# A change to a kernel

A Trainium2 kernel in Tile. Each change is traced through the code before it is run; then its result is given, and at the end why.

## The inputs

From the reference program:

~~~python
kernel_name = 'mk_gnn_resnorm_d4_gnn_r8_2e389d'
~~~

The reference program's inputs, by name, type and shape:

~~~text
x: float32 [12500, 32]
src: int32 [200000]
dst: int32 [200000]
edge_attr_10: float32 [200000, 10]
edge_attr_3: float32 [200000, 3]
edge_attr_5: float32 [200000, 5]
edge_weight: float32 [200000]
edge_weight1: float32 [200000, 1]
L0_gnn_W: float32 [6, 8, 8]
L1_gnn_lambda_max: float32 [1]
L1_gnn_cheb_W: float32 [96, 32]
L1_gnn_cheb_b: float32 [32]
L1_gnn_gat_W_src: float32 [32, 32]
L1_gnn_gat_b_src: float32 [32]
L1_gnn_gat_W_dst: float32 [32, 32]
L1_gnn_gat_b_dst: float32 [32]
L1_gnn_gat_attn: float32 [1, 32]
L2_gnn_W1: float32 [10, 16]
L2_gnn_W2: float32 [16, 896]
~~~

## The kernel

This version passes the check below. Parts that the changes do not touch are left out, as marked.

~~~python
# ... lines 1 to 5 stand in the diff
from concourse.bass import ds
from concourse.masks import make_identity
from concourse._compat import with_exitstack
F32 = mybir.dt.float32
I32 = mybir.dt.int32
I16 = mybir.dt.int16
BF16 = mybir.dt.bfloat16
AF = mybir.ActivationFunctionType
ALU = mybir.AluOpType
AX = mybir.AxisListType
PSUM = bass.MemoryType.PSUM
DRAM = bass.MemoryType.DRAM
PE = mybir.EngineType.PE
DVE = mybir.EngineType.DVE
P = 128
N, E, D, M = 12500, 200000, 32, 8
NB = -(-N // P)
NP = NB * P
TAIL = N - (NB - 1) * P
U, GT = 4, 4
C = U * GT
NTICK = -(-E // (C * P))
NT = NTICK * C
NG = NTICK * GT
EP = NT * P
W = 2
NBW = NB + W
ST, DC, CH, PITCH, BF = 68, 6144, 3072, 13, 46
SA, KT = 10, 16
# ... lines 35 to 42 left out
class Graph:
    def __init__(self, ctx, tc, a):
        nc = self.nc = tc.nc
        self.tc, self.a = tc, a
        const = ctx.enter_context(tc.tile_pool(name="const", bufs=1))
        self.ident = const.tile([P, P], F32, name="ident")
        make_identity(nc, self.ident)
        self.identb = const.tile([P, P], BF16, name="identb")
        nc.vector.tensor_copy(self.identb, self.ident)
# ... lines 52 to 56 left out
        self.pw = const.tile([P, W], F32, name="pw")
        nc.gpsimd.iota(self.pw, pattern=[[P, W]], base=0, channel_multiplier=1,
                       allow_small_or_imprecise_dtypes=True)
        self.dstf = const.tile([P, NG, U], F32, name="dstf")
        self.b0 = const.tile([P, NG], F32, name="b0")
        self.bcur = const.tile([P, NG], F32, name="bcur")
        self.bi = const.tile([1, NG], I32, name="bi")
# ... lines 64 to 66 left out
        with tc.tile_pool(name="pre", bufs=1) as pre, \
                tc.tile_pool(name="preps", bufs=2, space=PSUM) as pps:
# ... lines 69 to 87 left out
            for k, o in ((0, self.b0), (1, span)):
                bc = pps.tile([P, NG], F32, name="bc")
                for c in range(4):
                    nc.tensor.matmul(bc[:, c * K:(c + 1) * K],
                                     mm[:, k * 4 + c:k * 4 + c + 1].to_broadcast([K, P]),
                                     self.ident[:K, :K], start=True, stop=True)
                nc.vector.tensor_copy(o, bc)
            widest = pre.tile([P, 1], F32, name="widest")
            nc.vector.tensor_reduce(widest, span, AX.X, ALU.max)
# ... lines 97 to 102 left out
    def over_edges(self, name, gathers, tiles, body, engines=(DVE,), before=None, dt=F32, unroll=2,
# ... lines 104 to 106 left out
        width, tdt = gathers[0].shape[1], gathers[0].dtype
        nc.vector.tensor_copy(self.bcur, self.b0)
        with tc.tile_pool(name=f"{name}_pipe", bufs=1) as pool, \
                tc.tile_pool(name=f"{name}_oh", bufs=ohbufs) as ohp, tc.For_i(0, self.rounds, 1):
            self.begin(self.bcur, before)
            nc.vector.tensor_scalar(self.bcur, self.bcur, float(W), float(NB), op0=ALU.add,
                                    op1=ALU.min)
            def load(pipe, s):
                idx = pipe.intermediate_tile([P, ng, C], I32, name="idx")
                nc.sync.dma_start(idx, a["ends"][ds(s, 1), :, 0:ng, :].rearrange("o p n c -> p (o n) c"))
                return idx
            def gather(pipe, s, idx):
                g = pipe.intermediate_tile([P, C, ng, width], tdt, name="g")
                for c in range(C):
                    for k, table in enumerate(gathers):
                        nc.gpsimd.indirect_dma_start(
                            out=g[:, c, k, :], out_offset=None, in_=table[:, :],
                            in_offset=bass.IndirectOffsetOnAxis(ap=idx[:, k, c:c + 1], axis=0))
                got = [g]
                for k, (shape, source) in enumerate(tiles):
                    t = pipe.intermediate_tile(shape, source(0).dtype, name=f"in{k}")
                    nc.sync.dma_start(t, source(s))
                    got.append(t)
                return tuple(got)
            def compute(pipe, s, got):
                g, *rest = got if isinstance(got, tuple) else (got,)
                def block(q, engines=engines):
                    return nc.values_load(self.bi[0:1, ds(s * GT + q, 1)], engines=engines,
                                          min_val=0, max_val=NB)
                def onehot(q):
                    return self.onehot(ohp, s * GT + q, dt)
                body(s, g, rest, block, onehot)
            tc.For_i_pipelined([load, gather, compute], 0, NTICK, 1, pool=pool, unroll=unroll,
                               staged_num_bufs=bufs)
    def begin(self, b, before=None):
        nc = self.nc
        nc.vector.tensor_copy(self.bi, b[0:1, :])
        nc.vector.scalar_tensor_tensor(
            self.rel, b[:, :, None].to_broadcast([P, NG, U]), -float(P), self.dstf,
# ... lines 146 to 152 stand in the diff
            src = one.tile([P, NT], I32, name="src")
            nc.sync.dma_start(src, a["src_col"])
# ... lines 155 to 162 stand in the diff
                if t >= NTICK:
# ... lines 164 to 174 stand in the diff
                    nc.sync.dma_start(i, source(t))
                    got.append(i)
                state[t] = got
    def block(self, k, after=(), engines=(DVE,)):
        with ExitStack() as stack:
            for i in after:
                stack.enter_context(self.tc.issue_after(i.ins))
            return self.nc.values_load(self.bi[0:1, ds(k, 1)], engines=engines, min_val=0, max_val=NB)
    def onehot(self, pool, k, dt):
        oh = pool.tile([P, U, W * P], dt, name="oh")
        for u in range(U):
            self.nc.vector.tensor_scalar(oh[:, u, :], self.iota if dt is F32 else self.iotab,
                                         self.relf[:, ds(k * U + u, 1)], None, op0=ALU.is_equal)
        return oh
    def add_to_nodes(self, psum, acc, b, oh, feat, width):
        nc = self.nc
        ps = psum.tile([P, W, width], F32, name="ps")
        for h in range(W):
            for u in range(U):
                nc.tensor.matmul(ps[:, h, :], oh[:, u, h * P:(h + 1) * P], feat(u),
                                 start=(u == 0), stop=(u == U - 1))
        to = acc[:, ds(b, W), 0:width]
        return nc.vector.tensor_tensor(to, to, ps, op=ALU.add)
class Counts:
    def __init__(self, ctx, tc, a, gr, dram):
        self.nc, self.tc, self.a, self.gr = tc.nc, tc, a, gr
        self.matrix = dram.tile([NP, 1 << PITCH], BF16, name="matrix")
        self.keyrow = dram.tile([NTICK, C * P], F32, name="keyrow")
        const = ctx.enter_context(tc.tile_pool(name="counts", bufs=1))
        self.flag = const.tile([1, 1], F32, name="flag")
        self.flagi = const.tile([1, 2], I32, name="flagi")
    def order(self, row16):
        nc, tc, a = self.nc, self.tc, self.a
        with tc.tile_pool(name="row", bufs=1) as rp, \
                tc.tile_pool(name="rowps", bufs=1, space=PSUM) as rps:
            dst = rp.tile([NTICK, C, P], I32, name="dst")
            nc.scalar.dma_start(dst.rearrange("s c e -> s (c e)"), a["dst_row"])
            src = rp.tile([NTICK, C, P], I32, name="src")
            nc.scalar.dma_start(src.rearrange("s c e -> s (c e)"), a["src_row"])
            r16 = rp.tile([NTICK, C * P], I16, name="r16")
            nc.vector.tensor_copy(r16, dst.rearrange("s c e -> s (c e)"))
            nc.scalar.dma_start(row16[:, :], r16)
            mn = rp.tile([NTICK, C], F32, name="mn")
            mx = rp.tile([NTICK, C], F32, name="mx")
            nc.vector.tensor_reduce(mn, dst, AX.X, ALU.min)
            nc.vector.tensor_reduce(mx, dst, AX.X, ALU.max)
            key = rp.tile([NTICK, C * P], I32, name="key")
            nc.vector.tensor_single_scalar(key, dst.rearrange("s c e -> s (c e)"), KEY - 1,
                                           op=ALU.bitwise_and)
            keyf = rp.tile([NTICK, C * P], F32, name="keyf")
            nc.vector.scalar_tensor_tensor(keyf, src.rearrange("s c e -> s (c e)"), float(KEY), key,
                                           op0=ALU.mult, op1=ALU.add)
            nc.scalar.dma_start(self.keyrow[:, :], keyf)
            nx = rp.tile([NTICK, 2 * C], F32, name="nx")
            nc.vector.memset(nx, 1.0e9)
            nc.vector.tensor_copy(nx[:, 0:C], mn)
            nc.sync.dma_start(nx[0:NTICK - 1, C:], mn[1:NTICK, :])
            mxn = rp.tile([NTICK, C], F32, name="mxn")
# ... lines 233 to 238 left out
            of = rp.tile([NTICK, 5], F32, name="of")
# ... lines 240 to 261 left out
            sums = rp.tile([NTICK, 1], F32, name="sums")
# ... lines 263 to 265 left out
            ps = rps.tile([1, 1], F32, name="ps")
# ... lines 267 to 272 left out
    def clear(self, s, zero):
        self.nc.scalar.dma_start(self.matrix[ds(s * P, P), 0:DC], zero)
    def build(self):
        nc, tc, a, gr = self.nc, self.tc, self.a, self.gr
        T0, T1 = SA * C, ST * C
        with tc.tile_pool(name="cnt", bufs=1) as one, tc.tile_pool(name="cntw", bufs=2) as work, \
                tc.tile_pool(name="cntps", bufs=1, space=PSUM) as psum:
            val = one.tile([P, T1], BF16, name="val")
            nc.vector.memset(val, 0.0)
            with tc.If(self.simple() > 0):
                src = one.tile([P, T1], I32, name="src")
# ... lines 284 to 290 left out
                at = one.tile([P, T1], I32, name="at")
# ... lines 292 to 311 left out
                def place(eq, others, tiles, sp):
# ... lines 313 to 326 left out
                    to = work.tile([P, k], I32, name=f"to{others}")
# ... lines 328 to 337 left out
                last = []
                for b in range((T1 - T0) // KT):
                    t = T0 + b * KT
                    row = work.tile([P, KT + 2, P], F32, name="row")
# ... lines 342 to 354 left out
                    for k in range(KT):
# ... lines 356 to 359 left out
                        else:
                            last = [i]
# ... lines 362 to 388 left out
            ps = psum.tile([1, P], F32, name="ps")
# ... lines 390 to 396 left out
def split3(nc, pool, name, y, shape, y3=None):
    *outer, n = shape
    if y3 is None:
        y3 = pool.tile([P, *outer, 3, n], BF16, name=f"{name}3")
    r = pool.tile([P, *outer, n], F32, name=f"{name}r")
    nc.scalar.copy(y3[:, :, 0, :], y)
    nc.vector.tensor_tensor(r, y, y3[:, :, 0, :], op=ALU.subtract)
    nc.scalar.copy(y3[:, :, 1, :], r)
    nc.vector.tensor_tensor(y3[:, :, 2, :], r, y3[:, :, 1, :], op=ALU.subtract)
    return y3
def layernorm(tc, x, add):
    nc = tc.nc
    with tc.tile_pool(name="ln", bufs=1) as pool:
# ... lines 410 to 426 left out
    to = table.rearrange("(b p) d -> p b d", p=P)
# ... lines 428 to 431 left out
def kernel_body(ctx: ExitStack, tc: tile.TileContext, a: dict, out: bass.AP):
    nc = tc.nc
    gr = Graph(ctx, tc, a)
    ident = gr.ident
    node = ctx.enter_context(tc.tile_pool(name="node", bufs=1))
    dram = ctx.enter_context(tc.tile_pool(name="tables", bufs=1, space=DRAM))
    tables = [dram.tile([NP, D], F32, name=f"table{k}") for k in range(2)]
# ... lines 439 to 441 left out
    counts = Counts(ctx, tc, a, gr, dram)
# ... lines 443 to 445 left out
    half = NB // 2
# ... lines 447 to 452 left out
    with tc.tile_pool(name="l0a", bufs=1) as outer:
        acc = outer.tile([P, NB, D + 1], F32, name="acc")
        with tc.tile_pool(name="l0", bufs=1) as one, tc.tile_pool(name="l0w", bufs=2) as work:
# ... lines 456 to 468 left out
                    ft = work.tile([P, C, F0], F32, name="ft")
# ... lines 470 to 552 left out
                src = one.tile([P, (NTICK - ST) * C], I32, name="src")
# ... lines 554 to 580 left out
                        pt = psum.tile([P, per, D], F32, name="pt", tag="ps")
# ... lines 582 to 602 left out
                        oh = ohp.tile([P, U, W * P], BF16, name="oh")
# ... lines 604 to 617 left out
                acc3 = one.tile([P, NBW, 3 * D], F32, name="acc3")
# ... lines 619 to 626 left out
    with tc.tile_pool(name="l1", bufs=1) as one, ExitStack() as after:
# ... lines 628 to 647 left out
        with tc.tile_pool(name="cheb", bufs=1) as cp:
            X = cp.tile([P, NB, 3 * D], F32, name="X")
# ... lines 650 to 652 left out
            for layer in range(2):
# ... lines 654 to 668 left out
                with tc.tile_pool(name=f"mm{layer}", bufs=3) as work, \
                        tc.tile_pool(name=f"mmps{layer}", bufs=2, space=PSUM) as psum:
                    for b in range(0, NB, 4):
                        n = min(4, NB - b)
                        pt = psum.tile([3 * D, 4, P], F32, name="pt")
# ... lines 674 to 677 left out
                        po = psum.tile([P, 4, D], F32, name="po")
# ... lines 679 to 683 left out
        att = after.enter_context(tc.tile_pool(name="att", bufs=1))
        fd3 = att.tile([P, NBW, 3, D], BF16, name="fd3")
        nc.vector.memset(fd3[:, NB:, :, :], 0.0)
        with tc.tile_pool(name="gmm", bufs=3) as work, \
                tc.tile_pool(name="gmmps", bufs=2, space=PSUM) as psum:
# ... lines 689 to 692 left out
                pt = psum.tile([D, 4, P], F32, name="pt")
# ... lines 694 to 697 left out
                po = psum.tile([P, 4, 2, D], F32, name="po")
# ... lines 699 to 708 left out
        acc3 = att.tile([P, NBW, 3 * (D + 1)], F32, name="acc3")
        nc.vector.memset(acc3, 0.0)
        ncol = att.tile([P, NG, W], F32, name="ncol")
        ncolf = ncol.rearrange("p g w -> p (g w)")
        sel = att.tile([3 * C, C, P], BF16, name="sel")
        with tc.tile_pool(name="selp", bufs=1) as sp:
# ... lines 715 to 718 left out
        def before(bcur):
# ... lines 720 to 722 left out
        def attend(name, over, deep):
            with tc.tile_pool(name=f"{name}w", bufs=2) as work, \
                    tc.tile_pool(name=f"{name}o", bufs=deep) as keep, \
                    tc.tile_pool(name=f"{name}pr", bufs=2, space=PSUM) as psr, \
                    tc.tile_pool(name=f"{name}pp", bufs=1, space=PSUM) as psp:
                last = []
                def prep(s, gx, row):
                    oht = keep.tile([P, GT, W, U * P], BF16, name="oht")
                    pf = work.tile([P, C, 3, D], F32, name="pf", bufs=1)
                    for q in range(GT):
                        for w in range(W):
                            i = nc.vector.tensor_scalar(
                                oht[:, q, w, :], row[:, q * U * P:(q + 1) * U * P],
                                ncolf[:, ds((s * GT + q) * W + w, 1)], None, op0=ALU.is_equal)
                        b = gr.block(s * GT + q, [i, *last], (PE,))
                        ps = psp.tile([P, U, 3 * D], F32, name="pf")
                        for u in range(U):
                            for w in range(W):
                                i = nc.tensor.matmul(
                                    ps[:, u, :], oht[:, q, w, u * P:(u + 1) * P],
                                    fd3[:, ds(b + w, 1)].rearrange("p o k d -> p (o k d)"),
                                    start=(w == 0), stop=(w == W - 1))
                        last[:] = [i] if isinstance(s, int) or q < GT - 1 else []
                        nc.scalar.copy(pf[:, q * U:(q + 1) * U],
                                       ps.rearrange("p u (k d) -> p u k d", k=3))
                    z = work.tile([P, C, D], F32, name="z", bufs=1)
                    nc.vector.tensor_tensor(z, pf[:, :, 0, :], pf[:, :, 1, :], op=ALU.add)
                    nc.vector.tensor_tensor(z, z, pf[:, :, 2, :], op=ALU.add)
                    nc.vector.tensor_tensor(z, z, gx, op=ALU.add)
                    nc.vector.scalar_tensor_tensor(z, z, 0.2, z, op0=ALU.mult, op1=ALU.max)
                    nc.vector.tensor_tensor(z, z, attn[:, None, :].to_broadcast([P, C, D]), op=ALU.mult)
                    lg = keep.tile([P, 1, C], F32, name="lg")
                    nc.vector.tensor_reduce(lg[:, 0, :], z, AX.X, ALU.add)
                    l3 = split3(nc, work, "l", lg, (1, C))
                    pt = psp.tile([3 * C, P], BF16, name="pt")
                    nc.tensor.transpose(pt, l3.rearrange("p o k c -> p (o k c)"), gr.identb)
                    lt = work.tile([3 * C, P], BF16, name="lt")
                    nc.scalar.copy(lt, pt)
                    return gx, oht, lg, lt
                def main(s, gx, oht, lg, lt):
                    mo = work.tile([P, GT * W, 1], F32, name="mo")
                    mw = work.tile([P, GT * W, 1], F32, name="mw")
                    for q in range(GT):
                        pr = psr.tile([P, U * P], F32, name="pr")
                        for u in range(U):
                            i = nc.tensor.matmul(pr[:, u * P:(u + 1) * P], sel[:, q * U + u, :], lt,
                                                 start=True, stop=True)
                        pen = work.tile([P, W, U * P], BF16, name="pen")
                        nc.scalar.activation(pen, oht[:, q], AF.Copy, scale=-LOW, bias=LOW)
                        b = gr.block(s * GT + q, [i])
                        here = mx[:, ds(b, W)]
                        nc.vector.tensor_copy(mo[:, q * W:(q + 1) * W, 0], here)
                        for w in range(W):
                            k = q * W + w
                            junk = work.tile([P, U * P], BF16, name="junk")
                            nc.vector.tensor_tensor_reduce(junk, pen[:, w, :], pr, 1.0, mo[:, k, :],
                                                           op0=ALU.add, op1=ALU.max,
                                                           accum_out=mw[:, k, :])
                        nc.vector.tensor_copy(here, mw[:, q * W:(q + 1) * W, 0])
                    return gx, oht, lg, mo, mw
                def post(s, gx, oht, lg, mo, mw):
# ... lines 784 to 796 left out
                    ft = work.tile([P, C, D + 1], F32, name="ft", bufs=1)
# ... lines 798 to 800 left out
                    f3 = split3(nc, work, "ft", ft, (C, D + 1))
                    for q in range(GT):
                        po = psp.tile([P, U, W * P], BF16, name="po")
# ... lines 804 to 807 left out
                        oh = work.tile([P, U, W * P], BF16, name="oh")
                        nc.scalar.copy(oh, po)
                        b = gr.block(s * GT + q, [i])
                        ps = psp.tile([P, W, 3 * (D + 1)], F32, name="ps", bufs=2)
# ... lines 812 to 816 left out
                        for w in range(W):
                            to = acc3[:, ds(b + w, 1), :].rearrange("p o f -> p (o f)")
# ... lines 819 to 826 left out
        with way.Else():
            attend("gl", lambda prep, main, post: gr.over_edges(
                "gatg", [tables[0]], [([P, C * P], rows_of)],
                lambda s, g, rest, block, onehot: post(s, *main(s, *prep(s, g[:, :, 0, :], *rest))),
                before=before, dt=BF16), 2)
# ... lines 832 to 837 left out
        nc.vector.tensor_tensor(h, acc3[:, 0:NB, 0:D], den[:, :, None].to_broadcast([P, NB, D]),
# ... lines 839 to 841 left out
    store_table(nc, tables[1], x)
    with tc.tile_pool(name="l2a", bufs=1) as outer:
        acc3 = outer.tile([P, NBW, 3 * D], F32, name="acc3")
        nc.vector.memset(acc3, 0.0)
        with tc.tile_pool(name="l2", bufs=1) as one:
# ... lines 847 to 849 left out
            R = P // U
            w1 = one.tile([U * 10, U, R], F32, name="w1")
# ... lines 852 to 854 left out
            with tc.tile_pool(name="w2p", bufs=1) as wp:
# ... lines 856 to 859 left out
                for u in range(U):
                    nc.sync.dma_start(w1[u * 10:(u + 1) * 10, u, 0:16], a["W1"])
                    for e in range(2):
                        for k, r in enumerate(((0, 2, 4), (1, 3, 6))[e]):
                            nc.sync.dma_start(wz[u * R + e * 16:u * R + (e + 1) * 16,
                                                 k * 8:(k + 1) * 8, :], a["W2i"][:, r])
                        nc.scalar.dma_start(rv[u * R:u * R + 16, e], a["W2"][:, 5 + e])
# ... lines 867 to 870 left out
                nc.vector.scalar_tensor_tensor(wv, rv[:, 1], -ve / 3.0, wv, op0=ALU.mult, op1=ALU.add)
            wzf = wz.rearrange("p o c -> p (o c)")
            wvf = wv.rearrange("p o i -> p (o i)")
            w1f = w1.rearrange("p u c -> p (u c)")
            xd3 = one.tile([P, NBW, 3, D], BF16, name="xd3")
            nc.vector.memset(xd3[:, NB:, :, :], 0.0)
            with tc.tile_pool(name="nv", bufs=1) as np_:
                split3(nc, np_, "xd", x, (NB, D), xd3[:, 0:NB])
                nv = np_.tile([P, NT, 3], F32, name="nv")
                nc.sync.dma_start(nv, a["vec_col"])
                nn = np_.tile([P, NT, 4], F32, name="nn")
                r = np_.tile([P, NT], F32, name="r")
                nc.scalar.dma_start(r, a["norm_col"])
                nc.vector.tensor_scalar(nn[:, :, 3], r, TANH_GAIN, None, op0=ALU.mult)
                sq = np_.tile([P, NT, 3], F32, name="sq")
                nc.scalar.activation(sq, nv, AF.Square)
                nc.vector.tensor_reduce(r, sq, AX.X, ALU.add)
                nc.scalar.activation(r, r, AF.Sqrt)
                nc.vector.reciprocal(r, r)
                nc.vector.tensor_tensor(nn[:, :, 0:3], nv, r[:, :, None].to_broadcast([P, NT, 3]),
                                        op=ALU.mult)
                nc.sync.dma_start(normal[:, :], nn.rearrange("p t j -> p (t j)"))
            ncol = one.tile([P, NG, W], F32, name="ncol")
            ncolf = ncol.rearrange("p g w -> p (g w)")
            def before(bcur):
# ... lines 896 to 1046 stand in the diff
        layernorm(tc, x, acc3[:, 0:NB, 0:D])
    with tc.tile_pool(name="l3s", bufs=1) as one:
        t = one.tile([P, NB, D], F32, name="t")
        y3 = one.tile([P, NB, 3, D], BF16, name="y3")
        with tc.tile_pool(name="sp3", bufs=1) as sp:
            store_table(nc, tables3[4], split3(nc, sp, "y", x, (NB, D), y3))
        sums("l3", tables3[4], y3, t)
        layernorm(tc, x, t)
    nc.sync.dma_start(out[0:(NB - 1) * P, :].rearrange("(b p) d -> p b d", p=P), x[:, :NB - 1, :])
    nc.sync.dma_start(out[(NB - 1) * P:N, :], x[:TAIL, NB - 1, :])
def _layout(i):
    import numpy as np
    def edges(v, pad):
        v = np.asarray(v)
        return np.concatenate([v, np.full((EP - E, *v.shape[1:]), pad, v.dtype)])
    def columns(v):
        return np.ascontiguousarray(v.reshape(NT, P, *v.shape[1:]).swapaxes(0, 1))
    def ticks(v):
        return np.ascontiguousarray(v.reshape(NTICK, C, P, *v.shape[1:]).swapaxes(1, 2))
    src, dst = edges(i["src"], 0), edges(i["dst"], NP - 1)
    vec = edges(i["edge_attr_3"], 1)
    w = np.asarray(i["L0_gnn_W"])
    w0 = np.zeros((F0, D + 1), w.dtype)
    scale = np.ones((F0, 1), w.dtype)
    w0[0:8, 0:8] = w[0]
# ... lines 1072 to 1082 left out
    w2_scale = np.zeros((U, 2, 16, 3), w.dtype)
# ... lines 1084 to 1088 left out
    return {
        "x": np.ascontiguousarray(i["x"]),
        "ends": np.ascontiguousarray(np.stack([ticks(src), ticks(dst)], 1).swapaxes(1, 2)),
        "dst_col": columns(dst),
        "src_col": columns(src),
        "dst_row": dst.reshape(NTICK, C * P),
        "src_row": src.reshape(NTICK, C * P),
        "sh": ticks(np.concatenate([edges(i["edge_weight1"], 0), vec, edges(i["edge_attr_5"], 0)], 1)),
        "vec_col": columns(vec),
        "norm_col": columns(edges(i["edge_weight"], 0)),
        "emb": np.ascontiguousarray(edges(i["edge_attr_10"], 0).reshape(NTICK, GT, U, P, 10)
                                    .transpose(0, 2, 4, 1, 3).reshape(NTICK, U * 10, GT, P)),
# ... lines 1101 to 1128 left out
~~~

## The check

Each version is built for the chip and then run in the instruction-level simulator with its race detector on. The run must end, and the outputs must be finite and agree with the reference within bounds. A version can fail by a data race, a semaphore race, a deadlock, NaN or inf, wrong values, a read of memory that it has not written, or a refusal by the build. The simulator fills memory that was never written with NaN and refuses most reads of bytes that still belong to an earlier tile. Tile gives a tile its slot at its first write; tiles of one tag take their slots in the order in which the code first writes them, while other ready work may be reordered; a deadlock over slots is found when the kernel is built.

## Change 1, to the kernel above

~~~diff
--- before.py
+++ after.py
@@ -1,5 +1,6 @@
 import math
 from contextlib import ExitStack, nullcontext
+from types import SimpleNamespace
 import concourse.bass as bass
 import concourse.tile as tile
 from concourse import mybir
@@ -146,7 +147,7 @@
             op0=ALU.mult, op1=ALU.add)
         if before is not None:
             before(b)
-    def straight_on(self, name, table, tiles, steps, order, before=None, between=None, bufs=2):
+    def straight_on(self, name, table, tiles, steps, order, before=None, bufs=2):
         nc, tc, a = self.nc, self.tc, self.a
         with tc.tile_pool(name=f"{name}_ix", bufs=1) as one, \
                 tc.tile_pool(name=f"{name}_rows", bufs=2) as rows:
@@ -155,8 +156,6 @@
             self.begin(self.b0, before)
             state = {}
             for t in range(NTICK + len(steps)):
-                if between is not None:
-                    between.clear()
                 for k in order:
                     if 0 <= t - 1 - k < NTICK:
                         state[t - 1 - k] = steps[k](t - 1 - k, *state[t - 1 - k])
@@ -164,11 +163,9 @@
                     continue
                 g = rows.tile([P, C, table.shape[1]], table.dtype, name="g", bufs=bufs)
                 for c in range(C):
-                    with tc.issue_after(between[c]) if between else nullcontext():
-                        nc.gpsimd.indirect_dma_start(
-                            out=g[:, c, :], out_offset=None, in_=table[:, :],
-                            in_offset=bass.IndirectOffsetOnAxis(ap=src[:, t * C + c:t * C + c + 1],
-                                                                axis=0))
+                    nc.gpsimd.indirect_dma_start(
+                        out=g[:, c, :], out_offset=None, in_=table[:, :],
+                        in_offset=bass.IndirectOffsetOnAxis(ap=src[:, t * C + c:t * C + c + 1], axis=0))
                 got = [g]
                 for k, (shape, source, n) in enumerate(tiles):
                     i = rows.tile(shape, source(0).dtype, name=f"in{k}", bufs=n)
@@ -896,151 +893,242 @@
                 for w in range(W):
                     nc.vector.tensor_scalar(ncol[:, :, w], bcur, float(P), gr.pw[:, w:w + 1],
                                             op0=ALU.mult, op1=ALU.add)
-            def gated(name, over):
-                with tc.tile_pool(name=f"{name}w", bufs=2) as work, \
-                        tc.tile_pool(name=f"{name}v", bufs=1) as work1, \
-                        tc.tile_pool(name=f"{name}oh", bufs=2 * GT) as ohp, \
-                        tc.tile_pool(name=f"{name}pw", bufs=2, space=PSUM) as psw, \
-                        tc.tile_pool(name=f"{name}pp", bufs=1, space=PSUM) as psp:
-                    products, last = [], []
-                    def prep(s, g, row, emb, n):
-                        oht = work1.tile([P, GT, W, U * P], BF16, name="oht")
-                        xe = work1.tile([P, C, D], F32, name="xe")
-                        ohs = []
-                        for q in range(GT):
-                            if q % 2 == 0:
-                                xd = work1.tile([P, 2 * U, 3, D], F32, name="xd")
-                            for w in range(W):
-                                i = nc.vector.tensor_scalar(
-                                    oht[:, q, w, :], row[:, q * U * P:(q + 1) * U * P],
-                                    ncolf[:, ds((s * GT + q) * W + w, 1)], None, op0=ALU.is_equal)
-                            b = gr.block(s * GT + q, [i, *last], (PE,))
-                            ps = psp.tile([P, U, 3 * D], F32, name="pd")
+            class Gated:
+                def __init__(self, ctx, name):
+                    self.work = ctx.enter_context(tc.tile_pool(name=f"{name}w", bufs=2))
+                    self.work1 = ctx.enter_context(tc.tile_pool(name=f"{name}v", bufs=1))
+                    self.ohp = ctx.enter_context(tc.tile_pool(name=f"{name}oh", bufs=3 * GT))
+                    self.psw = ctx.enter_context(tc.tile_pool(name=f"{name}pw", bufs=2, space=PSUM))
+                    self.psp = ctx.enter_context(tc.tile_pool(name=f"{name}pp", bufs=1, space=PSUM))
+                def start(self, s, g, row, emb, n):
+                    t = SimpleNamespace(s=s, g=g, row=row, emb=emb, n=n, oht=[None] * GT, oh=[None] * GT,
+                                        pw=[None] * PAIRS, p=[None] * PAIRS, vs=[None] * PAIRS)
+                    t.xe = self.work1.tile([P, C, D], F32, name="xe")
+                    t.z = self.work1.tile([P, C, 32], F32, name="z")
+                    t.xk = self.work.tile([P, C, 3, 2, M], F32, name="xk")
+                    t.pr = self.work1.tile([P, C, 2, M, 3], F32, name="pr")
+                    return t
+                def nodes(self, t, q):
+                    t.oht[q] = self.work.tile([P, W, U * P], BF16, name="oht", bufs=3)
+                    for w in range(W):
+                        nc.vector.tensor_scalar(
+                            t.oht[q][:, w, :], t.row[:, q * U * P:(q + 1) * U * P],
+                            ncolf[:, ds((t.s * GT + q) * W + w, 1)], None, op0=ALU.is_equal)
+                def own(self, t, q):
+                    b = gr.block(t.s * GT + q, (), (PE,))
+                    ps = self.psp.tile([P, U, 3 * D], F32, name="pd")
+                    for u in range(U):
+                        for w in range(W):
+                            nc.tensor.matmul(ps[:, u, :], t.oht[q][:, w, u * P:(u + 1) * P],
+                                             xd3[:, ds(b + w, 1)].rearrange("p o k d -> p (o k d)"),
+                                             start=(w == 0), stop=(w == W - 1))
+                    if q % 2 == 0:
+                        t.xd = self.work1.tile([P, 2 * U, 3, D], F32, name="xd")
+                    at = (q % 2) * U
+                    nc.scalar.copy(t.xd[:, at:at + U], ps.rearrange("p u (k d) -> p u k d", k=3))
+                    po = self.psp.tile([P, U, W * P], BF16, name="po")
+                    for u in range(U):
+                        for w in range(W):
+                            nc.tensor.transpose(po[:, u, w * P:(w + 1) * P],
+                                                t.oht[q][:, w, u * P:(u + 1) * P], gr.identb)
+                    t.oh[q] = self.ohp.tile([P, U, W * P], BF16, name="oh")
+                    nc.scalar.copy(t.oh[q], po)
+                def rows(self, t, half):
+                    o = t.xe[:, half * 2 * U:(half + 1) * 2 * U, :]
+                    nc.vector.tensor_tensor(o, t.xd[:, :, 0, :], t.xd[:, :, 1, :], op=ALU.add)
+                    nc.vector.tensor_tensor(o, o, t.xd[:, :, 2, :], op=ALU.add)
+                def split(self, t, e, part):
+                    of = (t.g, t.xe)[e]
+                    xv = of[:, :, M:].rearrange("p c (m j) -> p c m j", j=3)
+                    if part == 0:
+                        nc.scalar.copy(t.z[:, :, e * M:(e + 1) * M], of[:, :, 0:M])
+                    elif part == 1:
+                        nc.scalar.copy(t.xk[:, :, :, e, :], xv.rearrange("p c m j -> p c j m"))
+                    else:
+                        nc.vector.tensor_tensor(t.pr[:, :, e], xv, t.n[:, :, None, 0:3]
+                                                .to_broadcast([P, C, M, 3]), op=ALU.mult)
+                def along(self, t):
+                    nc.vector.tensor_reduce(t.z[:, :, 16:32], t.pr.rearrange("p c e m j -> p c (e m) j"),
+                                            AX.X, ALU.add)
+                def turn(self, t):
+                    t.zT = self.work.tile([P, GT, P], F32, name="zT")
+                    pt = self.psp.tile([P, GT, P], F32, name="pt")
+                    for q in range(GT):
+                        nc.tensor.transpose(pt[:, q, :],
+                                            t.z[:, q * U:(q + 1) * U, :].rearrange("p u i -> p (u i)"),
+                                            ident)
+                    nc.scalar.copy(t.zT, pt)
+                def hidden_rows(self, t):
+                    t.hT = self.work.tile([P, GT, P], F32, name="hT")
+                    pt = self.psp.tile([P, GT, P], F32, name="pt")
+                    nc.tensor.matmul(pt.rearrange("p q e -> p (q e)"), w1f,
+                                     t.emb.rearrange("p q e -> p (q e)"), start=True, stop=True)
+                    nc.scalar.activation(t.hT, pt, AF.Relu)
+                def hidden(self, t):
+                    t.h = self.work.tile([P, GT, U, R], F32, name="h")
+                    pt = self.psp.tile([P, GT, P], F32, name="pt")
+                    for q in range(GT):
+                        nc.tensor.matmul(pt[:, q, :], t.emb[:, q, :], w1f, start=True, stop=True)
+                    nc.scalar.activation(t.h.rearrange("p q u c -> p q (u c)"), pt, AF.Relu)
+                def weights(self, t, i):
+                    q, v = i // 2, i % 2 * 2
+                    if i == 0:
+                        t.r = self.work.tile([P, C, 48], F32, name="r")
+                    t.pw[i] = pw = self.psw.tile([P, 2, 512], F32, name="pw")
+                    for k in range(2):
+                        rows = slice((v + k) * R, (v + k + 1) * R)
+                        nc.tensor.matmul(pw[:, k, 0:384], t.zT[rows, q, :], wzf[rows, :],
+                                         start=True, stop=True)
+                    for k in range(2):
+                        rows = slice((v + k) * R, (v + k + 1) * R)
+                        nc.tensor.matmul(pw[:, k, 384:512], t.hT[rows, q, :], wvf[rows, :],
+                                         start=True, stop=True)
+                def times_h(self, t, i):
+                    q, v = i // 2, i % 2 * 2
+                    t.p[i] = self.work.tile([P, 2, 48, 16], F32, name="p")
+                    nc.vector.tensor_tensor(
+                        t.p[i][:, :, 0:24, :], t.pw[i][:, :, 0:384].rearrange("p k (o c) -> p k o c", c=16),
+                        t.h[:, q, v:v + 2, None, 0:16].to_broadcast([P, 2, 24, 16]), op=ALU.mult)
+                    t.vs[i] = self.work.tile([P, 2, 128], F32, name="vs")
+                    nc.scalar.copy(t.vs[i], t.pw[i][:, :, 384:512])
+                def times_x(self, t, i):
+                    for k in range(2):
+                        nc.gpsimd.tensor_tensor(
+                            t.p[i][:, k, 24:48, :].rearrange("p (k o) i -> p k o i", k=3),
+                            t.vs[i][:, k].rearrange("p (o i) -> p o i", i=16)[:, None]
+                            .to_broadcast([P, 3, 8, 16]),
+                            t.xk[:, 2 * i + k].rearrange("p k e m -> p k (e m)")[:, :, None, :]
+                            .to_broadcast([P, 3, 8, 16]), op=ALU.mult)
+                def add_up(self, t, i):
+                    nc.vector.tensor_reduce(t.r[:, 2 * i:2 * i + 2, :], t.p[i], AX.X, ALU.add)
+                def tanh(self, t):
+                    t.th = self.work1.tile([P, C, 16], F32, name="th")
+                    nc.scalar.activation(t.th, t.r[:, :, 0:16], AF.Tanh)
+                    t.ft = self.work1.tile([P, C, D], F32, name="ft")
+                    nc.scalar.copy(t.ft[:, :, 0:M], t.th[:, :, 0:M])
+                def features(self, t):
+                    fv = t.ft[:, :, M:].rearrange("p c (o k) -> p c o k", k=3)
+                    nc.vector.tensor_tensor(fv, t.r[:, :, 16:24, None].to_broadcast([P, C, M, 3]),
+                                            t.n[:, :, None, 0:3].to_broadcast([P, C, M, 3]), op=ALU.mult)
+                    nc.vector.tensor_tensor(fv, fv, t.r[:, :, 24:48].rearrange("p c (k o) -> p c o k", k=3),
+                                            op=ALU.add)
+                    nc.vector.tensor_tensor(fv, fv, t.th[:, :, M:, None].to_broadcast([P, C, M, 3]),
+                                            op=ALU.mult)
+                    nc.vector.tensor_tensor(t.ft, t.ft, t.n[:, :, 3:4].to_broadcast([P, C, D]), op=ALU.mult)
+                def part(self, t, k):
+                    if k == 0:
+                        t.f3 = self.work1.tile([P, C, 3, D], BF16, name="f3")
+                        nc.scalar.copy(t.f3[:, :, 0, :], t.ft)
+                    elif k == 1:
+                        t.fr = self.work1.tile([P, C, D], F32, name="fr")
+                        nc.vector.tensor_tensor(t.fr, t.ft, t.f3[:, :, 0, :], op=ALU.subtract)
+                    elif k == 2:
+                        nc.scalar.copy(t.f3[:, :, 1, :], t.fr)
+                    else:
+                        nc.vector.tensor_tensor(t.f3[:, :, 2, :], t.fr, t.f3[:, :, 1, :], op=ALU.subtract)
+                def sums(self, t, half):
+                    t.ps = self.psp.tile([P, 2, W, 3 * D], F32, name="ps")
+                    for k in range(2):
+                        q = 2 * half + k
+                        for w in range(W):
                             for u in range(U):
-                                for w in range(W):
-                                    nc.tensor.matmul(
-                                        ps[:, u, :], oht[:, q, w, u * P:(u + 1) * P],
-                                        xd3[:, ds(b + w, 1)].rearrange("p o k d -> p (o k d)"),
-                                        start=(w == 0), stop=(w == W - 1))
-                            at = (q % 2) * U
-                            nc.scalar.copy(xd[:, at:at + U], ps.rearrange("p u (k d) -> p u k d", k=3))
-                            po = psp.tile([P, U, W * P], BF16, name="po")
-                            for u in range(U):
-                                for w in range(W):
-                                    i = nc.tensor.transpose(po[:, u, w * P:(w + 1) * P],
-                                                            oht[:, q, w, u * P:(u + 1) * P], gr.identb)
-                            last[:] = [i] if isinstance(s, int) or q < GT - 1 else []
-                            oh = ohp.tile([P, U, W * P], BF16, name="oh")
-                            nc.scalar.copy(oh, po)
-                            ohs.append(oh)
-                            if q % 2:
-                                o = xe[:, (q - 1) * U:(q + 1) * U, :]
-                                nc.vector.tensor_tensor(o, xd[:, :, 0, :], xd[:, :, 1, :], op=ALU.add)
-                                nc.vector.tensor_tensor(o, o, xd[:, :, 2, :], op=ALU.add)
-                        z = work1.tile([P, C, 32], F32, name="z")
-                        xk = work.tile([P, C, 3, 2, M], F32, name="xk")
-                        pr = work1.tile([P, C, 2, M, 3], F32, name="pr")
-                        for e, of in ((0, g), (1, xe)):
-                            xv = of[:, :, M:].rearrange("p c (m j) -> p c m j", j=3)
-                            nc.scalar.copy(z[:, :, e * M:(e + 1) * M], of[:, :, 0:M])
-                            nc.scalar.copy(xk[:, :, :, e, :], xv.rearrange("p c m j -> p c j m"))
-                            nc.vector.tensor_tensor(pr[:, :, e], xv, n[:, :, None, 0:3]
-                                                    .to_broadcast([P, C, M, 3]), op=ALU.mult)
-                        nc.vector.tensor_reduce(z[:, :, 16:32], pr.rearrange("p c e m j -> p c (e m) j"),
-                                                AX.X, ALU.add)
-                        zT = work.tile([P, GT, P], F32, name="zT")
-                        pt = psp.tile([P, GT, P], F32, name="pt")
-                        for q in range(GT):
-                            nc.tensor.transpose(pt[:, q, :],
-                                                z[:, q * U:(q + 1) * U, :].rearrange("p u i -> p (u i)"),
-                                                ident)
-                        nc.scalar.copy(zT, pt)
-                        hT = work.tile([P, GT, P], F32, name="hT")
-                        pt = psp.tile([P, GT, P], F32, name="pt")
-                        nc.tensor.matmul(pt.rearrange("p q e -> p (q e)"), w1f,
-                                         emb.rearrange("p q e -> p (q e)"), start=True, stop=True)
-                        nc.scalar.activation(hT, pt, AF.Relu)
-                        h = work.tile([P, GT, U, R], F32, name="h")
-                        pt = psp.tile([P, GT, P], F32, name="pt")
-                        for q in range(GT):
-                            nc.tensor.matmul(pt[:, q, :], emb[:, q, :], w1f, start=True, stop=True)
-                        nc.scalar.activation(h.rearrange("p q u c -> p q (u c)"), pt, AF.Relu)
-                        return n, ohs, zT, hT, h, xk
-                    def main(s, n, ohs, zT, hT, h, xk):
-                        r = work.tile([P, C, 48], F32, name="r")
-                        for q in range(GT):
-                            for v in range(0, U, 2):
-                                pw = psw.tile([P, 2, 512], F32, name="pw")
-                                for k in range(2):
-                                    rows = slice((v + k) * R, (v + k + 1) * R)
-                                    nc.tensor.matmul(pw[:, k, 0:384], zT[rows, q, :], wzf[rows, :],
-                                                     start=True, stop=True)
-                                for k in range(2):
-                                    rows = slice((v + k) * R, (v + k + 1) * R)
-                                    nc.tensor.matmul(pw[:, k, 384:512], hT[rows, q, :], wvf[rows, :],
-                                                     start=True, stop=True)
-                                p = work.tile([P, 2, 48, 16], F32, name="p", bufs=3)
-                                nc.vector.tensor_tensor(
-                                    p[:, :, 0:24, :],
-                                    pw[:, :, 0:384].rearrange("p k (o c) -> p k o c", c=16),
-                                    h[:, q, v:v + 2, None, 0:16].to_broadcast([P, 2, 24, 16]),
-                                    op=ALU.mult)
-                                vs = work.tile([P, 2, 128], F32, name="vs", bufs=3)
-                                nc.scalar.copy(vs, pw[:, :, 384:512])
-                                for k in range(2):
-                                    c = q * U + v + k
-                                    i = nc.gpsimd.tensor_tensor(
-                                        p[:, k, 24:48, :].rearrange("p (k o) i -> p k o i", k=3),
-                                        vs[:, k].rearrange("p (o i) -> p o i", i=16)[:, None]
-                                        .to_broadcast([P, 3, 8, 16]),
-                                        xk[:, c].rearrange("p k e m -> p k (e m)")[:, :, None, :]
-                                        .to_broadcast([P, 3, 8, 16]), op=ALU.mult)
-                                    products.append(i.ins)
-                                nc.vector.tensor_reduce(r[:, q * U + v:q * U + v + 2, :], p, AX.X,
-                                                        ALU.add)
-                        return n, ohs, r
-                    def post(s, n, ohs, r):
-                        th = work1.tile([P, C, 16], F32, name="th")
-                        nc.scalar.activation(th, r[:, :, 0:16], AF.Tanh)
-                        ft = work1.tile([P, C, D], F32, name="ft")
-                        fv = ft[:, :, M:].rearrange("p c (o k) -> p c o k", k=3)
-                        nc.vector.tensor_tensor(fv, r[:, :, 16:24, None].to_broadcast([P, C, M, 3]),
-                                                n[:, :, None, 0:3].to_broadcast([P, C, M, 3]),
-                                                op=ALU.mult)
-                        nc.vector.tensor_tensor(fv, fv,
-                                                r[:, :, 24:48].rearrange("p c (k o) -> p c o k", k=3),
-                                                op=ALU.add)
-                        nc.vector.tensor_tensor(fv, fv, th[:, :, M:, None].to_broadcast([P, C, M, 3]),
-                                                op=ALU.mult)
-                        nc.scalar.copy(ft[:, :, 0:M], th[:, :, 0:M])
-                        i = nc.vector.tensor_tensor(ft, ft, n[:, :, 3:4].to_broadcast([P, C, D]),
-                                                    op=ALU.mult)
-                        f3 = split3(nc, work1, "ft", ft, (C, D))
-                        for q in range(GT):
-                            b = gr.block(s * GT + q, [i])
-                            gr.add_to_nodes(psp, acc3, b, ohs[q],
-                                            lambda u: f3[:, q * U + u].rearrange("p k d -> p (k d)"),
-                                            3 * D)
-                    over(products, prep, main, post)
+                                nc.tensor.matmul(t.ps[:, k, w, :], t.oh[q][:, u, w * P:(w + 1) * P],
+                                                 t.f3[:, q * U + u].rearrange("p k d -> p (k d)"),
+                                                 start=(u == 0), stop=(u == U - 1))
+                def add(self, t, q):
+                    to = acc3[:, ds(gr.block(t.s * GT + q), W), :]
+                    nc.vector.tensor_tensor(to, to, t.ps[:, q % 2], op=ALU.add)
+            PAIRS = C // 2
             def loads(t):
                 return (row16[ds(t, 1), :].to_broadcast([P, C * P]),
                         a["emb"][ds(t, 1)].rearrange("o k q e -> k (o q) e"),
                         normal[:, ds(t * (C * 4), C * 4)].rearrange("p (c j) -> p c j", j=4))
             shapes = ([P, C * P], [U * 10, GT, P], [P, C, 4])
-            def straight(products, prep, main, post):
-                gr.straight_on("l2", tables[1],
-                               [(shapes[k], lambda t, k=k: loads(t)[k], (2, 2, 4)[k]) for k in range(3)],
-                               [prep, main, post], (2, 0, 1), before, products)
-            def looped(products, prep, main, post):
+            def looped(do):
                 def body(s, g, rest, block, onehot):
-                    post(s, *main(s, *prep(s, g[:, :, 0, :], *rest)))
+                    t = do.start(s, g[:, :, 0, :], *rest)
+                    for q in range(GT):
+                        do.nodes(t, q)
+                        do.own(t, q)
+                        if q % 2:
+                            do.rows(t, q // 2)
+                    for e in range(2):
+                        for k in range(3):
+                            do.split(t, e, k)
+                    do.along(t)
+                    do.turn(t)
+                    do.hidden_rows(t)
+                    do.hidden(t)
+                    for i in range(PAIRS):
+                        do.weights(t, i)
+                        do.times_h(t, i)
+                        do.times_x(t, i)
+                        do.add_up(t, i)
+                    do.tanh(t)
+                    do.features(t)
+                    for k in range(4):
+                        do.part(t, k)
+                    for half in range(2):
+                        do.sums(t, half)
+                        for k in range(2):
+                            do.add(t, 2 * half + k)
                 gr.over_edges("l2g", [tables[1]],
                               [(shapes[k], lambda t, k=k: loads(t)[k]) for k in range(3)],
                               body, before=before, dt=BF16, unroll=2)
-            with tc.If(counts.good > 0) as way:
-                gated("l2s", straight)
-            with way.Else():
-                gated("l2l", looped)
+            def straight(do):
+                with tc.tile_pool(name="l2ix", bufs=1) as ixp, tc.tile_pool(name="l2in", bufs=2) as inp:
+                    src = ixp.tile([P, NT], I32, name="src")
+                    nc.sync.dma_start(src, a["src_col"])
+                    gr.begin(gr.b0, before)
+                    ticks, got = {}, {}
+                    def call(s, what, *args):
+                        if 0 <= s < NTICK:
+                            getattr(do, what)(ticks[s], *args)
+                    beside = (
+                        ((1, "nodes", 0), (1, "hidden_rows"), (-1, "tanh"), (-2, "add", 2), (-2, "add", 3)),
+                        ((-1, "features"), (1, "own", 0), (1, "nodes", 1)),
+                        ((-1, "part", 0), (1, "own", 1), (1, "nodes", 2), (1, "split", 0, 2)),
+                        ((1, "split", 0, 0), (-1, "part", 1), (1, "rows", 0), (1, "own", 2), (1, "nodes", 3)),
+                        ((-1, "part", 2), (1, "split", 0, 1), (1, "own", 3)),
+                        ((-1, "part", 3), (1, "hidden"), (1, "rows", 1)),
+                        ((1, "split", 1, 2), (1, "along"), (1, "split", 1, 0), (1, "split", 1, 1),
+                         (-1, "sums", 0)),
+                        ((1, "turn"), (-1, "add", 0), (-1, "add", 1), (-1, "sums", 1)))
+                    with tc.manual_schedule():
+                        for s in range(-2, NTICK + 2):
+                            new = s + 2
+                            if new < NTICK:
+                                g = inp.tile([P, C, D], F32, name="g")
+                                got[new] = [g]
+                                for k in range(3):
+                                    o = inp.tile(shapes[k], loads(0)[k].dtype, name=f"in{k}",
+                                                 bufs=(2, 2, 4)[k])
+                                    nc.sync.dma_start(o, loads(new)[k])
+                                    got[new].append(o)
+                            if 0 <= s + 1 < NTICK:
+                                ticks[s + 1] = do.start(s + 1, *got.pop(s + 1))
+                            for i in range(PAIRS):
+                                if i + 1 < PAIRS:
+                                    call(s, "weights", i + 1)
+                                call(s, "times_h", i)
+                                if new < NTICK:
+                                    for c in (2 * i, 2 * i + 1):
+                                        at = new * C + c
+                                        nc.gpsimd.indirect_dma_start(
+                                            out=g[:, c, :], out_offset=None, in_=tables[1][:, :],
+                                            in_offset=bass.IndirectOffsetOnAxis(ap=src[:, at:at + 1], axis=0))
+                                call(s, "times_x", i)
+                                if i:
+                                    call(s, "add_up", i - 1)
+                                else:
+                                    call(s - 1, "add_up", PAIRS - 1)
+                                for d, what, *args in beside[i]:
+                                    call(s + d, what, *args)
+                            call(s + 1, "weights", 0)
+            with tc.If(counts.good > 0) as way, ExitStack() as arm:
+                straight(Gated(arm, "l2s"))
+            with way.Else(), ExitStack() as arm:
+                looped(Gated(arm, "l2l"))
         for k in (1, 2):
             nc.vector.tensor_tensor(acc3[:, :, 0:D], acc3[:, :, 0:D],
                                     acc3[:, :, k * D:(k + 1) * D], op=ALU.add)
~~~

### Trace

1. The diff, in order.
 - `SimpleNamespace` is imported.
 - `straight_on` loses `between`, with its `clear()` and its `issue_after` on the gathers.
 - `gated` becomes class `Gated`. `oht` goes from one [P,GT,W,U*P] tile to [P,W,U*P] with `bufs=3`; `oh` goes from 2*GT to 3*GT slots; `p` and `vs` go from 3 slots to 2; `ps` becomes [P,2,W,3*D].
 - `looped` calls the methods in the old order, without the `gr.block(..., [i, *last])` edges.
 - `straight` gets its own pools (`src`, `g`, `in0..2`) and a hand-written software pipeline under `tc.manual_schedule()`.
 - The two If arms each build a `Gated` with an ExitStack.

2. Names. `PAIRS = C // 2` = 8 stands after the class but before any method runs, and methods resolve it in the enclosing function. `R`, `w1f`, `wzf`, `wvf`, `xd3`, `ncolf` are set above. The method names `sums`, `split`, `rows` live in class scope, so the later `sums("l3", ...)` still finds the outer function. Callers of `straight_on` outside this layer are partly left out; the old layer-2 caller, which gave the removed argument, is gone.

3. PSUM space. `pw` is [2,512] fp32 = 2 banks × 2 slots = 4. `pd` is 4*96*4 = 1536 B, one bank; `po` is 4*256*2 = 2048 B, one; `pt` is 2048 B, one; `ps` is 2*2*96*4 = 1536 B, one. The sum is 8 of 8, and no matmul output crosses a bank. The old sum was also 8.

4. SBUF per partition against the old arm: `oh` +4*2048 = +8192; `oht` 8192 to 6144, so −2048; `p` −6144; `vs` −1024. That nets −1024 bytes. The input tiles keep sizes and counts (2, 2, 2, 4). Space shrinks.

5. Is the first trip right? At s=-2, `new`=0 loads and gathers tick 0, and `start` is skipped since s+1=-1. At s=-1, `got.pop(0)` starts tick 0; all entries with d=1 run on tick 0, and `call(s + 1, "weights", 0)` makes `t.r` and `pw[0]` after `turn` at i=7. At s=0, the loop issues `weights` 1 before `times_h` 0. Nothing is used before creation.

6. The last trips, NTICK=98. At s=97 the main part of tick 97 runs, leaving `add_up` 7. At s=98, i=0 issues `call(s - 1, "add_up", 7)` ahead of `(-1, "tanh")`, and `sums` 0 and 1 and `add` 0 and 1 follow. At s=99, `(-2, "add", 2)` and 3 finish tick 97. The range ends at 99, so no tick is dropped.

7. Could the hand order ask for a slot whose release stands later on the same engine? Middle trip s, single-slot tags first.
 - `xd`: own 0 (i=1) and own 1 (i=2) fill one tile; `rows` 0 at i=3 precedes own 2 in that tuple; own 3 is at i=4 and `rows` 1 at i=5. The new `t.xd` comes after its reader.
 - `xe`: written i=3 and i=5, read by `split` 1 at i=6; the earlier tick ended in the earlier trip.
 - `z`: written i=3 and i=6, read by `turn` at i=7. `pr`: written i=2 and i=6, reduced by `along` straight after `split` 1,2.
 - `ps`: `sums` 0 at i=6, then `add` 0 and 1 before `sums` 1 in the i=7 tuple, then `add` 2 and 3 at i=0 of the next trip, well before the next `sums` 0.
 - `pt`: i=0, i=5, i=7, each with its ACT evacuation immediately behind.
 Every release precedes the claim that needs it.

8. Double-slot tags. `p`(i+1) takes the slot of `p`(i-1), whose `add_up` is issued at pair i before `times_h` i+1. Across trips, `p`(s,0) takes the slot of pair 6, added up at i=7. `vs`(i+1) needs `times_x` i-1, already queued. `pw`(i+1) needs `times_h` and the `vs` copy of i-1, already queued. `r`(s+1) is first written in trip s+1 and `r`(s) last read by `features` there; two slots hold both. `hT`, `h`, `zT`, `xk` of s+1 take the slots of s-1. Reducing three to two therefore costs overlap, not progress.

9. `oh` has twelve slots. At trip s, tick s+1 writes four, while s and s-1 are still held, because `sums` for s-1 runs at i=6 and i=7. That is exactly 12; the slots of s-2 were read in trip s-1. Eight would have blocked; twelve closes it. `oht` with three slots: nodes q+1 comes behind own q in written order, so three slots are enough.

10. Inputs. `in0`(s+2) takes row(s), last read by nodes 3 in trip s-1. `in1` takes emb(s), last read by `hidden` at i=5 of s-1. `in2` with four slots takes n(s-2), last read by `features` in trip s-1. `g`(s+2) takes g(s), whose splits ended in trip s-1. Good on all four.

11. Arithmetic. 2*i+k equals q*U+v+k. `z` columns are 0:8 and 8:16 from ACT and 16:32 from `along`, all before `turn`. `p` 0:24 comes from DVE and 24:48 from GpSimd, all before `add_up`. The residual parts alternate copy and subtract as `split3` did. `add` uses `t.ps[:, q % 2]` [P,2,96] against acc3 of the same shape, and `sums` fills k=0 and 1 for q=2*half+k.

12. Accumulation bits. In `sums` and `own` each start-to-stop group finishes before the next begins in the bank. The Trainium skill's PSUM page says a starting matmul clears bits, not data, over the bank, so finished groups keep their values. In `weights` each bank k is written only from its own row strip.

13. Engine rules. GpSimd's `times_x` reads `vs` and `xk` in SBUF and writes `p` in SBUF; the PSUM page bars that engine from PSUM, and none is touched. DVE's `times_h` and `add` each take one PSUM tensor input, the permitted number.

14. Do lost edges leave a race? `issue_after` only constrains order on one engine; data dependences come from Tile's tracking, which still covers all tiles. In `looped`, PE and DVE register loads may be hoisted, four each per tick; the build's register limit is not shown. Under `manual_schedule` each load sits beside its use.

15. Weighing. No ordering, slot, shape or value fault was found. The riskiest new access is the twelve-slot `oh` reuse, closed by `bufs=3 * GT` with `sums` at i=6 and 7 of the trip before the slots return. The residual doubt is register pressure in the looped arm and unseen callers. The forecast is a pass.

Verdict before the run: it passes the check (chance of passing: 77 in 100).

### Result

The version passed the check. It also gave the right result on a Trainium2 chip.

## Why change 1 passed

A near version deadlocked:

~~~text
DeadlockException: Deadlock detected!
Tile oh_97213 (needed by I-97214, InstTensorCopy from kernel.py::935) is waiting for a slot of tag 'oh' (without tag= or offset=, a tile's tag is its name) of pool 'l2soh' (bufs=11); all of that tag's slots are held by oh_96460, oh_96500, oh_96545, oh_96586, oh_96715, oh_96767, oh_96824, oh_96877, oh_97046, oh_97100, oh_97159.
Tile pw_97243 (needed by I-97244, InstMatmult from kernel.py::980) is waiting for a slot of tag 'pw' (without tag= or offset=, a tile's tag is its name) of pool 'l2spw' (bufs=2); all of that tag's slots are held by pw_97164, pw_97215.
[cut]
~~~

From that version to this one:

~~~diff
--- before.py
+++ after.py
@@ -898,5 +898,5 @@
                     self.work = ctx.enter_context(tc.tile_pool(name=f"{name}w", bufs=2))
                     self.work1 = ctx.enter_context(tc.tile_pool(name=f"{name}v", bufs=1))
-                    self.ohp = ctx.enter_context(tc.tile_pool(name=f"{name}oh", bufs=2 * GT + 3))
+                    self.ohp = ctx.enter_context(tc.tile_pool(name=f"{name}oh", bufs=3 * GT))
                     self.psw = ctx.enter_context(tc.tile_pool(name=f"{name}pw", bufs=2, space=PSUM))
                     self.psp = ctx.enter_context(tc.tile_pool(name=f"{name}pp", bufs=1, space=PSUM))
@@ -986,5 +986,5 @@
                 def times_h(self, t, i):
                     q, v = i // 2, i % 2 * 2
-                    t.p[i] = self.work.tile([P, 2, 48, 16], F32, name="p", bufs=3)
+                    t.p[i] = self.work.tile([P, 2, 48, 16], F32, name="p")
                     nc.vector.tensor_tensor(
                         t.p[i][:, :, 0:24, :], t.pw[i][:, :, 0:384].rearrange("p k (o c) -> p k o c", c=16),
~~~

The schedule could most easily break at the `oh` slots. Under `tc.manual_schedule()`, trip s writes four `oh` tiles for tick s+1: `own` 0 to 3 at i=1, 2, 3 and 4. Tick s's four tiles are still unread. Tick s-1's four are released only by its `sums` at i=6 and i=7. The peak is 4+4+4 = 12, which is what `bufs=3 * GT` gives with `GT` = 4.

The near version had `bufs=2 * GT + 3`, or 11. Its message says `oh_97213` waits while eleven tiles hold every slot. That fits `own` 3 asking at i=4, with the `sums` that would free a slot placed at i=6. The message does not name the tick, so that mapping is likely. The `pw` line is likely a link of the same deadlock: the ACT copy of `oh` cannot go, so the later ACT copy into `vs` that helps free a `pw` slot stays behind it, and on PE `weights` 7, which waits for that slot, stands ahead of `sums` 0.

The deciding rule comes from the message and the code: in a fixed order, a tag needs as many slots as it has tiles live before the first release, where that release is held behind the waiting write, by its engine's order or through other waits.

The kernel before the change had `bufs=2 * GT` = 8. There order `(2, 0, 1)` ran `post`, which reads tick t-3's tiles, before `prep` wrote tick t-1's. Only ticks t-2 and t-1 then overlapped.

The trace in hindsight. The forecast was right. Step 9 decided it: "exactly 12", held for ticks s-1, s and s+1, and the near version's failure with 11 slots confirms the count. One detail is false. Step 1 says `looped` calls the methods "in the old order". The copy of `t.th` into `t.ft` now precedes the three multiply-add operations of `features`, and `sums` issues the matmuls of two groups before the first `add`. Old `post` copied after them and added group by group. Neither affects the result. The pass settles step 14's doubt for the build, about register loads in the looped arm, and step 15's about unseen callers. Step 2 rested on lines left out, and step 14 on a register limit that is not shown. The byte and bank sums of steps 3 and 4 recount correctly.

To carry over. When a software pipeline is put into a fixed hand order, count for each tag the tiles written before the first one's last reader in that order, across all overlapping ticks, and compare that with `bufs`.
